# A change to a kernel

A Trainium2 kernel in raw Bass. Each change is traced through the code before it is run; then its result is given, and at the end why.

## The inputs

From the reference program:

~~~python
kernel_name = 'mk_decoder_postln_d1_seqx_r4_7f9eba'
~~~

The reference program's inputs, by name, type and shape:

~~~text
x: float32 [32, 112, 256]
ctx_1024: float32 [32, 375, 256]
mask_BxSxS2_ff0: float32 [32, 112, 375]
L0_attn_norm1_w: float32 [256]
L0_attn_in_proj_w: float32 [1064, 256]
L0_attn_conv_w: float32 [544, 1, 4]
L0_attn_conv_b: float32 [544]
L0_attn_A_param: float32 [8, 16]
L0_attn_dt_bias: float32 [8]
L0_attn_D_skip: float32 [8]
L0_attn_out_proj_w: float32 [256, 512]
L0_attn_out_proj_b: float32 [256]
L0_attn_norm2_w: float32 [256]
L0_attn_fc1_w: float32 [1024, 256]
L0_attn_fc1_b: float32 [1024]
L0_attn_fc2_w: float32 [256, 1024]
L0_attn_fc2_b: float32 [256]
L0_xattn_ln_g: float32 [256]
L0_xattn_ln_b: float32 [256]
L0_xattn_cln_g: float32 [256]
L0_xattn_cln_b: float32 [256]
L0_xattn_Wq: float32 [256, 1024]
L0_xattn_Wkv: float32 [256, 128]
L0_xattn_Wout: float32 [1024, 256]
L0_xattn_W1: float32 [256, 2048]
L0_xattn_W2: float32 [1024, 256]
L0_ffn_w1: float32 [1024, 256]
L0_ffn_b1: float32 [1024]
L0_ffn_w2: float32 [256, 1024]
L0_ffn_b2: float32 [256]
~~~

## The kernel

This version passes the check below. Parts that the changes do not touch are left out, as marked.

~~~python
from contextlib import ExitStack
import numpy as np
import concourse.bass as bass
from concourse import mybir
FP32 = mybir.dt.float32
INT32 = mybir.dt.int32
FP16 = mybir.dt.float16
FP8 = mybir.dt.float8e4
ALU = mybir.AluOpType
ACT = mybir.ActivationFunctionType
B, S, D = 32, 112, 256
J = 375
GB = 4
NG = B // GB
T = GB * S
KD = D // 128
# ... lines 17 to 20 left out
Q = 16
NQ = S // Q
HALF = Q // 2
HG = HM // 2
HID = 4 * D
KH = HID // 128
HA, DH = 16, 64
KA = HA * DH // 128
JT, JP = 3, 125
MAGIC = float(0x5F3759DF)
RMS_EPS, LN_EPS, BC_EPS = 1e-6, 1e-5, 1e-6
XR = 3
# ... lines 33 to 35 left out
    def __init__(self, sem, per, first=0, apart=None):
        self.sem, self.per, self.first, self.apart = sem, per, first, apart
    def value(self, i, k):
        return i * self.per + (k + self.first)
def hold(eng, count, i, k=0, apart=None):
    v = count.value(i, k)
    if isinstance(v, int) and v <= 0:
        return
    eng.wait_ge(count.sem, v)
    if apart is not None:
        eng.sem_inc(apart, 1)
# ... lines 47 to 65 left out
        self.nc, self.at = nc, at
# ... lines 67 to 71 left out
def mixer(nc, ctx0, PS, ident, i_in, x_dram, xm_dram, bc_roots, w):
    sb = Arena(nc, SCAN_AT)
# ... lines 74 to 103 left out
    sb = Arena(nc, MIXED_AT)
    w_out = sb("w_out", [128, KI, D])
    ua = sb("m_u", [128, KI, T])
    X = sb("m_X", [S, XR, GB, D])
    bo = sb("bo", [S, D])
    bf2 = sb("bf2", [S, D])
    xs = sb("m_xs", [S, GB, D])
# ... lines 111 to 122 left out
    def count(name, per):
        return Count(ctx0.enter_context(nc.semaphore(name)), per)
# ... lines 125 to 185 left out
    def bank(n):
        return PS[:, n, :]
# ... lines 188 to 193 left out
    def token(i, b):
# ... lines 195 to 209 left out
        for dst, src in ((cols[:, 0:26 + HG], w["cols"]), (w_in[:, :, 0:dt_bc], w["w_in"][:, :, 0:dt_bc]), (cw[:, :, :], w["cw"])):
# ... lines 211 to 215 left out
        for dst, src in ((w_out[:, :, :], w["w_out"]), (bo[:, :], w["bo"]), (fc1[:, :, :], w["fc1"]), (fc2[:, :, :], w["fc2"]), (bf2[:, :], w["bf2"])):
# ... lines 217 to 235 left out
    def tensor(pe, column_means):
# ... lines 237 to 288 left out
        def scan(i):
# ... lines 290 to 302 left out
            for b in range(GB):
# ... lines 304 to 307 left out
                for j in range(NQ):
                    rows, at = (j + 1) * Q, slice(j * HG * Q, (j + 1) * HG * Q)
                    for c in range(2):
                        for g in range(2):
                            part = slice(64 * g, 64 * g + 64)
# ... lines 313 to 351 left out
        def down(i, b0=0, b1=GB):
# ... lines 353 to 416 left out
    def scalar(act):
# ... lines 418 to 487 left out
        def heads(i, part):
# ... lines 489 to 491 left out
            for n in range(2 * part, 2 * part + 2):
                c, h = divmod(n, HG)
                act.activation(Lm[:, c, :, h, :], Lp[:, c, :].rearrange("p (k l) -> p k l", l=Q), ACT.Copy,
                               scale=hmask[:, h:h + 1]).then_inc(a_Lm.sem, 1)
# ... lines 496 to 565 left out
    def vector(dve, mean_weights, centred):
        def roots(i):
            sums, v, y, t = st[:, 0:8], st[:, 8:28], rr[:, :], st[:, 28:48]
# ... lines 569 to 679 left out
        def scan(i):
            def gate(b):
# ... lines 682 to 702 left out
        def result_b(i):
            def ready(b):
# ... lines 705 to 774 left out
        def result_half(c):
# ... lines 776 to 778 left out
            dve.tensor_tensor(dst, bank(4 + c)[0:S, :].rearrange("p (b d) -> p b d", d=D), dst, ALU.add).then_inc(b_s.sem, 1)
# ... lines 780 to 787 left out
    def gpsimd(pool):
# ... lines 789 to 816 left out
        def right(i):
# ... lines 818 to 825 left out
            pool.tensor_tensor(Ej[:, :, :, :], f_lo, f_hi[:, 0:1].to_broadcast([128, 2, GB, NQ - 1]), ALU.mult).then_inc(a_R.sem, 1)
# ... lines 827 to 829 left out
            pool.tensor_tensor(Ej[:, :, :, :], Ej[:, :, :, :], Xj[:, :, :, :], ALU.add).then_inc(a_R.sem, 1)
# ... lines 831 to 842 left out
            for j in range(1, NQ):
# ... lines 844 to 851 left out
                pool.tensor_tensor(Rb[:, :, :, j * S:j * S + m], r1[:, :, :, 0:m], r2[:, :, :, 0:m], ALU.add).then_inc(a_R.sem, 1)
                n += 1
                pool.wait_ge(a_R.sem, a_R.value(i, n))
        def residuals_b(i):
            pool.wait_ge(b_nv.sem, b_nv.value(i, b_nv.per))
            for c in range(2):
                dst = x1[:, i % XR, 2 * c:2 * c + 2, :]
                pool.tensor_tensor(dst, dst, X[:, i % XR, 2 * c:2 * c + 2, :], ALU.add).then_inc(b_r.sem, 1)
                pool.wait_ge(b_r.sem, b_r.value(i, 2 * c + 1))
                pool.tensor_tensor(dst, dst, bf2[:, :].unsqueeze(1).to_broadcast([S, 2, D]), ALU.add).then_inc(b_r.sem, 1)
# ... lines 862 to 878 left out
ROWS = 128
NP = HA // 2 * S // ROWS
STEPS = GB * NP
U = 2 * STEPS
NV = 4
NB = 2
SLOT = 4
# ... lines 886 to 894 stand in the diff
TH = GH * S
# ... lines 896 to 915 stand in the diff
    for n in range(QUERIES, KA):
        at[n - QUERIES, "X"].append(("query", n))
    return at
def schedule_first(at):
    first = {place: [piece for piece in at[place] if piece[0] not in ("gate", "value")] for place in at}
    tiles = [(kind, f) for f in range(KH) for kind in ("gate", "value")]
# ... lines 922 to 927 stand in the diff
AT_FIRST = schedule_first(AT)
START = [("token", 0), ("token", 1), ("mlp", 0), ("mlp", 1), ("query", 0), ("mlp", 2), ("query", 1), ("mlp", 3), ("query", 2),
# ... lines 930 to 936 left out
    if piece[0] in ("gate", "value"):
# ... lines 938 to 947 left out
        self.first, n0 = self.places([("start",) + x for x in STARTED] + [x for x in opening if x not in BEHIND])
        self.body, self.per = self.places(body)
        self.last, _ = self.places([x for x in body if x not in AHEAD])
        self.base = [n0[k] - self.per[k] for k in range(SEATS)]
    def places(self, order):
        n, at = [0] * SEATS, {}
# ... lines 954 to 967 left out
def norm_stats(dve, i, src, bn, mv, done, width, k0=0, ready=lambda b: None):
    for b in range(width):
        ready(b)
        dve.bn_stats(bn[:, b, :], src(b)).then_inc(done.sem, 1)
    for b in range(width):
        dve.wait_ge(done.sem, done.value(i, k0 + b + 1))
        dve.bn_aggr(mv[:, b, :], bn[:, b, :]).then_inc(done.sem, 1)
def norm_root(dve, i, mv, st, done, width, k0=0):
    v, y, t = st[:, 0:width], st[:, width:2 * width], st[:, 2 * width:3 * width]
    dve.wait_ge(done.sem, done.value(i, k0 + 2 * width))
    dve.tensor_scalar(v, mv[:, 0:width, 1], LN_EPS, None, ALU.add).then_inc(done.sem, 1)
    dve.wait_ge(done.sem, done.value(i, k0 + 2 * width + 1))
    rsqrt(dve, v, y, t, done, i, k0 + 2 * width + 1)
def norm_apply(dve, src, dst, mv, st, done, width):
    y = st[:, width:2 * width]
    for b in range(width):
        dve.tensor_scalar(dst(b), src(b), mv[:, b, 0:1], y[:, b:b + 1], ALU.subtract, ALU.mult).then_inc(done.sem, 1)
def attention(nc, ctx0, PS, apart, ident, xm_dram, ctx_dram, ctx_turned, roots_dram, mask_dram, out_dram, w):
    sb = Arena(nc, ARENA_AT)
# ... lines 987 to 992 left out
    kvb = sb("x_kvb", [128, 1])
    cgm = sb("x_cgm", [128, KD])
    wkv = sb("x_wkv", [128, KD, 2 * DH])
    X = sb("X", [S, XB, GB, D])
    wq = sb("x_wq", [128, KD, HA * DH])
    fb2 = sb("f_b2", [S, D])
    fw2q = sb("f_w2q", [128, KH, D], FP8)
    fb2q = sb("f_b2q", [S, D], FP16)
    xs = sb("x_xs", [S, GB, D])
    xn = sb("x_xn", [128, KD, T])
    qT = sb("x_qT", [128, GB, KA * S])
    ff = sb("x_ff", [128, KH, T])
# ... lines 1005 to 1027 stand in the diff
    assert sb.at <= ARENA_END
    def count(name, per, first=0):
        return Count(ctx0.enter_context(nc.semaphore(name)), per, first, apart)
# ... lines 1031 to 1041 left out
    s_q = count("f_q", 0)
    l_cx = count("x_lcx", 16 * GB)
# ... lines 1044 to 1049 stand in the diff
    w_mean = count("w_mean", 0)
    w_done = count("w_done", 0)
    l_mk = [count(f"x_lmk{n}", 16 * STEPS // SLOT) for n in range(SLOT)]
# ... lines 1053 to 1058 left out
    c_v = count("c_v", GB)
    h_s = count("h_s", U)
    h_m = count("h_m", U)
    h_e = count("h_e", U)
# ... lines 1063 to 1072 stand in the diff
    f_out = count("f_out", 16, 1)
    t_o = count("t_o", KD)
    t_oT = count("t_oT", KD)
    t_bk = count("t_bk", 1)
    t_so = count("t_so", 1)
    t_ln = count("t_ln", HLN)
    t_ft = count("t_ft", 1)
    t_fx = count("t_fx", 1)
# ... lines 1081 to 1083 left out
    t_s = count("t_s", 1)
    t_fl = count("t_fl", HLN)
    t_out = count("t_out", 16)
    def bank(n):
        return PS[:, n, :]
    def token(ap, i, b):
# ... lines 1090 to 1095 left out
    def filled(eng, it, piece):
        k, n = seats.before(it, piece)
        eng.wait_ge(full[k].sem, n + 1)
        return bank(MISC[k]), free[k].sem
    def emptied(eng, it, piece):
        k, n = seats.before(it, piece)
        eng.wait_ge(free[k].sem, n + 1)
    def back(i, p, n):
# ... lines 1104 to 1109 stand in the diff
        return slice(GH * h, GH * h + GH)
    def end_bank(h, c):
# ... lines 1112 to 1131 left out
    def centred(dve):
# ... lines 1133 to 1136 left out
        dve.tensor_copy(kvb[:, :], bank(4)[:, 2 * DH:2 * DH + 1]).then_inc(w_done.sem, 1)
    def sync(sp, mlp):
        def masks(i, p):
# ... lines 1140 to 1142 left out
            sp.dma_start(mk[:, p % SLOT, :], src).then_inc(l_mk[p % SLOT].sem, 16)
        def contexts(i, b):
            sp.dma_start(cx[:, :, :], ctx_dram[i * GB + b, :, :].rearrange("(p t) d -> p t d", p=JP)).then_inc(l_cx.sem, 16)
        def turned_in(i, b):
            sp.dma_start(cT[:, :, :], ctx_turned[i * GB + b, :, :].rearrange("(k p) j -> p k j", p=128)).then_inc(l_ct.sem, 16)
# ... lines 1148 to 1157 stand in the diff
        def roots_in(i, b):
            sp.wait_ge(l_rs.sem, l_rs.value(i, 16 * (b + 1)))
            sp.dma_start(rb[:, :], roots_dram[:, :].rearrange("p t -> (p t)").unsqueeze(0).to_broadcast([128, J])).then_inc(l_rb.sem, 16)
        def tokens_in(i):
# ... lines 1162 to 1174 stand in the diff
                    tokens_out(LAST)
                if first and p == MLP_NORM + 4:
# ... lines 1177 to 1195 left out
                if r == NP - 1:
                    values_in(g, n)
            if not first:
# ... lines 1199 to 1205 stand in the diff
        contexts(0, 0)
        scanned()
# ... lines 1208 to 1211 left out
        for dst, src in ((fw2[:, :, :], w["f_w2"]), (fb2[:, :], w["f_b2"])):
# ... lines 1213 to 1221 left out
        values_in(0, 0)
        group(0, first=True)
# ... lines 1224 to 1233 stand in the diff
        pool.wait_ge(l_w2.sem, 2 * 16)
        pool.tensor_scalar(w2[:, :, :], w2[:, :, :], 0.5, None, ALU.mult).then_inc(s_half.sem, 1)
    def tensor(pe, mlp):
        def scores(i, p):
            b, r = divmod(p, NP)
            for n in range(2) if p == 0 else (p + 1,) if p < NP else ():
# ... lines 1240 to 1271 stand in the diff
                emptied(pe, it - 1, ("value", KH - 1))
                to, _ = vacant(pe, it, ("out", c, 3))
            if c == 0 and n == 2:
                pe.wait_ge(o_c.sem, o_c.value(it, 0))
# ... lines 1276 to 1283 stand in the diff
            to, done = vacant(pe, it, piece)
            for k in range(KD):
                last = pe.matmul(to[:, 0:T], weights[:, k, at:at + 128], moving[:, k, :], start=(k == 0), stop=(k == KD - 1))
            last.then_inc(done, 1)
        def tokens(it, piece, src):
            to, done = vacant(pe, it, piece)
            k = piece[-1]
            for b in range(GB):
                last = pe.transpose(to[:, b * S:(b + 1) * S], src[:, b, k * 128:(k + 1) * 128], ident[0:S, 0:S])
            last.then_inc(done, 1)
        def part(it, piece):
# ... lines 1295 to 1297 left out
            elif kind == "back":
# ... lines 1299 to 1301 left out
                to, done = vacant(pe, it, piece)
# ... lines 1303 to 1318 left out
            elif kind == "value":
                up_tile(it, piece, w1, n * 128, xn)
# ... lines 1321 to 1327 stand in the diff
                        emptied(pe, it, ("ftoken", k))
                up_tile(it, piece, fw1, n * 128, fxn)
            elif kind == "down":
# ... lines 1331 to 1333 left out
                to, done = vacant(pe, it, piece)
# ... lines 1335 to 1339 left out
            elif kind == "kv":
                pe.wait_ge(c_ln.sem, c_ln.value(held_by(it, n), CLN * (n + 1)))
                to, done = vacant(pe, it, piece)
                for k in range(KD):
                    last = pe.matmul(to[:, 0:J], wkv[:, k, :], cT[:, k, :], start=(k == 0), stop=(k == KD - 1))
# ... lines 1345 to 1359 stand in the diff
                    if p == MLP_DOWN[2]:
                        emptied(pe, -1, ("kv", 0))
# ... lines 1362 to 1364 left out
        def end_out(h, c, k0, k1):
# ... lines 1366 to 1368 left out
            elif h == 1 and k0 == 0:
                if c == 0:
                    pe.wait_ge(t_oT.sem, t_oT.value(0, KD))
                else:
                    emptied(pe, NG - 1, ("down", 1))
            if k0 == KH:
# ... lines 1375 to 1381 stand in the diff
        def end_back(h):
            pe.wait_ge(t_oT.sem, t_oT.value(h, KD))
            if h == 0:
                emptied(pe, NG - 1, ("down", 0))
            else:
                pe.wait_ge(t_fx.sem, t_fx.value(0, 1))
            for b in range(GH):
                for c in range(KD):
                    at = b * D + c * 128
                    last = pe.transpose(bank(6)[0:S, at:at + 128], oT[:, c, (GH * h + b) * S:(GH * h + b + 1) * S], ident[:, :])
            last.then_inc(t_bk.sem, 1)
        def end_turn(h):
            to = bank((6, 5)[h])
            pe.wait_ge(t_ln.sem, t_ln.value(h, HLN))
# ... lines 1396 to 1402 stand in the diff
                pe.wait_ge(t_fx.sem, t_fx.value(h, 1))
# ... lines 1404 to 1411 stand in the diff
                    last = pe.matmul(bank(n % 4)[:, 0:TH], fw1[:, k, n * 128:(n + 1) * 128], half(fxn[:, k, :], h), start=(k == 0), stop=(k == KD - 1))
                last.then_inc(t_up.sem, 1)
        def end_down(h):
            pe.wait_ge(t_hq.sem, t_hq.value(h, KH))
            if h == 0:
                pe.wait_ge(o_c.sem, o_c.value(NG, 0))
            for b in range(GH):
                at = (GH * h + b) * S
                for k in range(KH):
                    last = pe.matmul(bank((4, 7)[h])[0:S, b * D:(b + 1) * D], hq[:, k, at:at + S], fw2q[:, k, :], start=(k == 0), stop=(k == KH - 1))
            last.then_inc(t_dn.sem, 1)
        def early(p):
            if p == 23:
                end_out(0, 0, 0, KH)
            elif p == 24:
                end_out(0, 0, KH, KH + KA)
# ... lines 1428 to 1441 left out
        for piece in START:
# ... lines 1443 to 1449 left out
        group(0, first=True)
# ... lines 1451 to 1453 left out
        pe.wait_ge(s_q.sem, 2)
# ... lines 1455 to 1489 stand in the diff
                filled(act, i - 1, ("out", KD - 1, 3))
# ... lines 1491 to 1497 stand in the diff
                src, done = filled(act, it, piece)
                if it >= 0:
                    emptied(act, it, ("value", KH - 1))
                act.activation(xn[:, n, :], src[:, 0:T], ACT.Identity, scale=ln_g[:, n:n + 1], bias=ln_b[:, n:n + 1]).then_inc(done, 1)
            elif kind == "query":
# ... lines 1503 to 1505 left out
                act.activation(qT[:, :, n * S:(n + 1) * S], src[:, 0:T].rearrange("p (b s) -> p b s", s=S), ACT.Copy,
                               scale=float(DH) ** -0.5).then_inc(done, 1)
            elif kind == "gate":
# ... lines 1509 to 1513 left out
                act.activation(th[:, n % 2, :], src[:, 0:T], ACT.Tanh, scale=0.5).then_inc(x_th.sem, 1)
            elif kind == "ftoken":
                src, done = filled(act, it, piece)
                act.activation(fxn[:, n, :], src[:, 0:T], ACT.Copy).then_inc(done, 1)
            elif kind == "up":
# ... lines 1519 to 1521 left out
                act.activation(hq[:, n, :], src[:, 0:T], ACT.Relu, bias=fb1[:, n:n + 1], saturate=False).then_inc(done, 1)
            elif kind == "kv":
# ... lines 1524 to 1526 left out
                act.wait_ge(c_v.sem, c_v.value(held_by(it, n), n + 1))
                act.activation(kT[DH:2 * DH, n % 2, :], src[0:DH, 0:J], ACT.Identity, bias=kvb[0:DH, :]).then_inc(done, 1)
            elif kind == "out" and n == 3:
# ... lines 1530 to 1532 left out
                act.activation(oT[:, piece[1], :], src[:, 0:T], ACT.Copy).then_inc(done, 1)
        def parts(it, p, slot, first, last):
            for piece in (AT_FIRST if first else AT)[p, slot]:
                if not (first and piece in BEHIND) and not (last and piece in AHEAD):
# ... lines 1537 to 1547 stand in the diff
                    end_out(0, p - (STEPS - 2))
        def end_out(h, c):
# ... lines 1550 to 1552 left out
            act.activation(half(oT[:, c, :], h), end_bank(h, c), ACT.Copy).then_inc(t_oT.sem, 1)
        def end_turned(h):
            act.wait_ge(t_ft.sem, t_ft.value(h, 1))
            act.activation(half(fxn[:, :, :], h), bank((6, 5)[h])[:, 0:KD * TH].rearrange("p (k t) -> p k t", k=KD), ACT.Copy).then_inc(t_fx.sem, 1)
        def end_up(h, n0, n1):
            for n in range(n0, n1):
                if h == 0 and n == 0:
                    filled(act, NG - 1, ("down", 1))
                act.wait_ge(t_up.sem, t_up.value(h, n + 1))
                act.activation(half(hq[:, n, :], h), bank(n % 4)[:, 0:TH], ACT.Relu, bias=fb1[:, n:n + 1], saturate=False).then_inc(t_hq.sem, 1)
        act.wait_ge(l_kv.sem, 2 * 16)
        act.wait_ge(w_done.sem, KD + 1)
        for piece in START:
            if piece[0] == "mlp":
                mlp(piece[1])
            else:
                part(-1, piece)
        group(0, first=True)
        act.wait_ge(l_up.sem, 2 * 16)
# ... lines 1572 to 1586 stand in the diff
        x_bn, c_bn, o_bn, f_bn = (bn[:, GB * n:GB * n + GB, :] for n in range(4))
        x_mv, c_mv, o_mv, f_mv = (mv[:, GB * n:GB * n + GB, :] for n in range(4))
        x_st, c_st, o_st, f_st = (st[:, 16 * n:16 * n + 12] for n in range(4))
        def highest(i, p):
            k = 2 * (p % SLOT)
            dve.wait_ge(l_mk[p % SLOT].sem, l_mk[p % SLOT].value(i, 16 * (p // SLOT + 1)))
            for e in range(2):
# ... lines 1594 to 1608 stand in the diff
                dve.wait_ge(l_cx.sem, l_cx.value(i, 16 * (b + 1)))
                norm_stats(dve, i, lambda t: cx[:, t, :], c_bn[0:JP], c_mv[0:JP], c_ln, JT, CLN * b)
# ... lines 1611 to 1617 left out
        def tokens_norm(it, stage):
            i = it + 1
            if stage == 0:
                dve.wait_ge(l_x[i % XB].sem, l_x[i % XB].value(i // XB + 1, 0))
# ... lines 1622 to 1628 left out
        def result_norm(i, stage):
            if stage == 0:
                norm_stats(dve, i, lambda b: so[:, b, :], o_bn[0:S], o_mv[0:S], o_ln, GB, ready=lambda b: dve.wait_ge(o_s.sem, o_s.value(i, b // 2 + 1)))
            elif stage == 1:
# ... lines 1633 to 1653 stand in the diff
                emptied(dve, it, ("gate", n))
# ... lines 1655 to 1670 stand in the diff
            elif kind == "down":
                i = it - 1
                src, done = filled(dve, it, piece)
# ... lines 1674 to 1708 stand in the diff
                    part(it, piece)
        def group(it, first=False, last=False):
            for p in range(STEPS):
# ... lines 1712 to 1717 stand in the diff
                at = TOKENS_FIRST if first else TOKENS
# ... lines 1719 to 1728 left out
                if first and p == 5:
                    dve.wait_ge(l_down.sem, 2 * 16)
                    dve.tensor_copy(fw2q[:, :, :], fw2, saturate=False).then_inc(s_q.sem, 1)
                    dve.tensor_copy(fb2q[:, :], fb2[:, :]).then_inc(s_q.sem, 1)
                    dve.wait_ge(s_q.sem, 2)
                parts(it, p, "X", first, last)
                parts(it, p, "Y", first, last)
                if not first and p in RESULT:
# ... lines 1737 to 1743 stand in the diff
        tokens_norm(-1, 0)
# ... lines 1745 to 1755 left out
        group(0, first=True)
# ... lines 1757 to 1772 stand in the diff
    bc_roots = nc.dram_tensor("bc_roots", (S, 2 * GB), FP32, kind="Internal").ap()
    roots = nc.dram_tensor("context_roots", (JP, JT), FP32, kind="Internal").ap()
    with ExitStack() as ctx:
        ident = ctx.enter_context(nc.sbuf_tensor("ident", [128, 128], FP32))
        i_in = ctx.enter_context(nc.semaphore("i_in"))
        apart = ctx.enter_context(nc.semaphore("waits_apart"))
        ctx.enter_context(nc.sbuf_tensor("arena", [128, ARENA_END - ARENA_AT], mybir.dt.int8))
# ... lines 1780 to 1799 left out
def lay_out(inp):
# ... lines 1801 to 1806 left out
    def rows(a):
# ... lines 1808 to 1844 left out
def kernel(**inputs):
# ... lines 1846 to 1855 left out
    turned = given("context_turned", context.transpose(0, 2, 1))
# ... lines 1857 to 1862 left out
~~~

## The check

Each version is built for the chip and then run in the instruction-level simulator with its race detector on. The run must end, and the outputs must be finite and agree with the reference within bounds. A version can fail by a data race, a semaphore race, a deadlock, NaN or inf, wrong values, a read of memory that it has not written, or a refusal by the build. The simulator fills memory that was never written with NaN and refuses most reads of bytes that still belong to an earlier tile.

## Change 1, to the kernel above

~~~diff
--- before.py
+++ after.py
@@ -886,9 +886,15 @@
 MISC = (6, 7, 5)
 SEATS = len(MISC)
 XB = 2
-RESULT, TOKENS, TOKENS_FIRST, FINAL = (10, 11, 12), (20, 21, 22), (16, 17, 20), {STEPS - 2: (0,), STEPS - 1: (1, 2)}
+RESULT, TOKENS, TOKENS_FIRST, FINAL = (12, 13, 16), (20, 23, 24), (16, 17, 20), {STEPS - 2: (0,), STEPS - 1: (1, 2)}
+BLK = 32
+RB = ROWS // BLK
+JC = 3
+JW = RB * JC * BLK
+LAG = 5
+PARTS = RB * RB
 CONTEXT = (0, 1, 4)
-VPARTS = DH // 32 * (ROWS // 32)
+VPARTS = DH // BLK * RB
 CROOT = 2 * JT + 1 + RSQRT
 CLN = CROOT + KD
 GH = GB // 2
@@ -896,20 +902,18 @@
 HLN = 3 * GH + 1 + RSQRT
 def schedule():
     at = {(p, s): [] for p in range(STEPS) for s in "XY"}
-    for c in range(KD):
-        for n in range(4):
-            at[4 * c + n + (1 if c or n >= 2 else 0), "Y"].append(("out", c, n))
+    for n, p in enumerate(OUT_AT):
+        at[p, "Y"].append(("out", n // 4, n % 4))
     for n, s in enumerate("XY"):
-        at[9, s].append(("back", n))
+        at[11, s].append(("back", n))
+        at[17, s].append(("ftoken", n))
+        at[25 + n, "Y"].append(("down", n))
+        at[26, s].append(("token", n))
     for f in range(KH):
-        at[W1_AT + f, "X"].append(("gate", f))
-        at[W1_AT + f, "Y"].append(("value", f))
-    for n, s in enumerate("XY"):
-        at[18, s].append(("ftoken", n))
-        at[24, s].append(("token", n))
-        at[25, s].append(("down", n))
+        at[GATE_AT[f], "X"].append(("gate", f))
+        at[VALUE_AT[f], "Y"].append(("value", f))
     for n in range(KH):
-        at[20 + n // 2, "XY"[n % 2]].append(("up", n))
+        at[UP_AT[n], "Y"].append(("up", n))
     for b in range(GB):
         at[(b - 1) % GB * NP + NP - 2, "X"].insert(0, ("kv", b))
     at[STEPS - 1, "Y"] += [("query", n) for n in range(QUERIES)]
@@ -922,6 +926,9 @@
     for n, piece in enumerate(tiles):
         first[W1_AT + n * 7 // 8, "Y"].append(piece)
     return first
+OUT_AT = (0, 3, 5, 6, 7, 8, 9, 10)
+GATE_AT, VALUE_AT = (9, 11, 13, 14, 15, 16, 17, 20), (10, 12, 13, 14, 16, 17, 19, 21)
+UP_AT = (18, 19, 20, 21, 22, 23, 23, 24)
 W1_AT = 10
 QUERIES = 3
 AT = schedule()
@@ -1005,23 +1012,23 @@
     cT = sb("x_cT", [128, KD, J])
     rb = sb("x_rb", [128, J])
     kT = sb("x_kT", [128, 2, J])
-    vT = sb("x_vT", [128, JT, ROWS])
-    va = sb("x_va", [JP, 2, JT, DH])
+    vT = sb("x_vT", [128, JW])
+    va = sb("x_va", [128, 2, JC, DH])
     mk = sb("x_mk", [ROWS, SLOT, J])
-    pr = sb("x_pr", [ROWS, 2 * SLOT, J])
+    pr = sb("x_pr", [ROWS, 2 * SLOT, JW])
     mx = sb("x_mx", [ROWS, 2 * SLOT])
     sums = sb("x_sum", [ROWS, 2 * SLOT])
     rc = sb("x_rc", [ROWS, 2 * SLOT])
-    pT = sb("x_pT", [JP, 2 * 2 * NV, JT, ROWS])
-    OT = sb("x_OT", [128, 2, GB, KA * S])
+    blocks = [sb(f"x_blk{n}", [ROWS, JW * 2 * width]) for n, width in enumerate((NV, NP - NV))]
+    pT = sb("x_pT", [128, JW * 2 * NV])
+    OT = [sb("x_OT0", [128, GB, KA * S])]
     w1 = sb("x_w1", [128, KD, 2 * HID])
     th = sb("x_th", [128, 2, T])
     hq = sb("f_hq", [128, KH, T], FP8)
     oT = sb("x_oT", [128, KD, T])
     fxn = sb("f_xn", [128, KD, T])
     so = sb("x_so", [S, GB, D])
-    x2 = sb("f_x2", [S, GB, D])
-    fs = sb("f_so", [S, GB, D])
+    OT.append(sb("x_OT1", [128, GB, KA * S]))
     wo = sb("x_wo", [128, KA, D])
     w2 = sb("x_w2", [128, KH, D])
     fw1 = sb("f_w1", [128, KD, HID])
@@ -1044,6 +1051,7 @@
     l_ct = count("x_lct", 16 * GB)
     l_va = [count(f"x_lva{n}", VPARTS * 16 * GB // 2) for n in range(2)]
     c_t = count("c_t", GB)
+    l_pt = count("x_lpt", 16 * PARTS * NB * GB)
     l_rs = count("x_lrs", 16 * GB)
     l_rb = count("x_lrb", 16 * GB)
     w_col = count("w_col", 0)
@@ -1063,10 +1071,10 @@
     h_r = count("h_r", STEPS)
     h_n = count("h_n", U)
     h_t = count("h_t", U)
-    h_c = count("h_c", U)
     h_o = count("h_o", NB * GB)
     o_c = count("o_c", 2 * GB)
     o_s = count("o_s", 2)
+    o_ff = count("o_ff", 1)
     o_ln = count("o_ln", LN)
     f_s = count("f_s", 2, 1)
     f_ln = count("f_ln", LN)
@@ -1104,6 +1112,8 @@
         return (i, p - n) if p >= n else (i - 1, p - n + STEPS)
     def batch(p):
         return p // NP * NB + p % NP // NV
+    def width_of(n):
+        return 2 * (NV if n % 2 == 0 else NP - NV)
     def half(ap, h):
         return ap[..., h * TH:(h + 1) * TH]
     def pair_of(h):
@@ -1148,10 +1158,21 @@
         def values_in(i, b):
             sp.wait_ge(c_t.sem, c_t.value(i, b + 1))
             hold(sp, h_o, i, NB * (b - 1))
-            for k in range(DH // 32):
-                for q in range(ROWS // 32):
-                    n = min(32, JP - 32 * q)
-                    sp.dma_start(va[32 * q:32 * q + n, b % 2, :, 32 * k:32 * k + 32], vT[32 * k:32 * k + n, :, 32 * q:32 * q + 32]).then_inc(l_va[b % 2].sem, 16)
+            for k in range(DH // BLK):
+                for q in range(RB):
+                    sp.dma_start(va[BLK * q:BLK * q + BLK, b % 2, :, BLK * k:BLK * k + BLK],
+                                 vT[BLK * k:BLK * k + BLK, q * JC * BLK:(q + 1) * JC * BLK].rearrange("p (t d) -> p t d", d=BLK)).then_inc(l_va[b % 2].sem, 16)
+        def turned_across(i, p):
+            if p % NP not in (NV - 1, NP - 1):
+                return
+            n = batch(p)
+            part = JC * BLK * width_of(n)
+            sp.wait_ge(h_t.sem, h_t.value(i, 2 * p + 2))
+            hold(sp, h_o, i, n)
+            for r in range(RB):
+                for q in range(RB):
+                    sp.dma_start(pT[BLK * q:BLK * q + BLK, r * part:(r + 1) * part],
+                                 blocks[n % 2][BLK * r:BLK * r + BLK, q * part:(q + 1) * part]).then_inc(l_pt.sem, 16)
         def roots_out(i, b):
             sp.wait_ge(c_ln.sem, c_ln.value(i, CLN * b + CROOT))
             sp.dma_start(roots_dram[:, :], st[0:JP, 16 + JT:16 + 2 * JT]).then_inc(l_rs.sem, 16)
@@ -1162,13 +1183,15 @@
             sp.dma_start(X[:, i % XB, :, :], xm_dram[i * GB:(i + 1) * GB, :, :].rearrange("b s d -> s b d")).then_inc(l_x[i % XB].sem, 16)
         def group(it, first=False, last=False):
             for p in range(STEPS):
-                if p == 12 and not first and not last:
+                if p == 13 and not first and not last:
                     sp.wait_ge(o_s.sem, o_s.value(it, 0))
                     tokens_in(it + 1)
                 if p + 3 < STEPS:
                     masks(it, p + 3)
                 elif not last:
                     masks(it + 1, p + 3 - STEPS)
+                if p >= 3 or not first:
+                    turned_across(*back(it, p, 3))
                 if first and p == 3:
                     tokens_out(LAST - 1)
                 if first and p == MLP_NORM + 2:
@@ -1199,7 +1222,7 @@
                 result(it - 1)
         def result(i):
             sp.wait_ge(f_ln.sem, f_ln.value(i, LN))
-            sp.dma_start(out_dram[i * GB:(i + 1) * GB, :, :].rearrange("b s d -> s b d"), fs[:, :, :]).then_inc(f_out.sem, 16)
+            sp.dma_start(out_dram[i * GB:(i + 1) * GB, :, :].rearrange("b s d -> s b d"), so[:, :, :]).then_inc(f_out.sem, 16)
         tokens_out, stored, scanned, mixed = mlp
         stored(0)
         tokens_in(0)
@@ -1224,10 +1247,11 @@
         for it in range(1, NG - 1):
             group(it)
         group(NG - 1, last=True)
+        turned_across(NG - 1, STEPS - 1)
         for h in range(2):
             b0 = (NG - 1) * GB + GH * h
             sp.wait_ge(t_fl.sem, t_fl.value(h, HLN))
-            sp.dma_start(out_dram[b0:b0 + GH, :, :].rearrange("b s d -> s b d"), fs[:, pair_of(h), :]).then_inc(t_out.sem, 16)
+            sp.dma_start(out_dram[b0:b0 + GH, :, :].rearrange("b s d -> s b d"), xs[:, pair_of(h), :]).then_inc(t_out.sem, 16)
         sp.wait_ge(f_out.sem, f_out.value(NG - 1, 0))
         sp.wait_ge(t_out.sem, t_out.value(2, 0))
     def gpsimd(pool):
@@ -1240,32 +1264,27 @@
                 emptied(pe, i - 1 if n < QUERIES or i == 0 else i, ("query", n))
             if r == 0:
                 emptied(pe, made_in(i, b), ("kv", b))
-            hold(pe, h_m, i, 2 * p)
+            hold(pe, h_m, i, 2 * p - 2)
             for e in range(2):
                 rows = slice(DH * e, DH * e + DH)
-                pe.matmul(bank(e)[:, 0:J], qT[rows, b, r * ROWS:(r + 1) * ROWS], kT[rows, b % 2, :], start=True, stop=True).then_inc(h_s.sem, 1)
-        def turn(i, p):
-            for e in range(2):
-                pe.wait_ge(h_n.sem, h_n.value(i, 2 * p + e + 1))
-                hold(pe, h_c, i, 2 * p + e - 1)
-                for t in range(JT):
-                    last = pe.transpose(bank(2 + e)[0:JP, t * ROWS:(t + 1) * ROWS], pr[:, 2 * (p % SLOT) + e, t * JP:(t + 1) * JP], ident[:, :])
-                last.then_inc(h_t.sem, 1)
+                pe.matmul(bank(2 * (p % 2) + e)[:, 0:J], qT[rows, b, r * ROWS:(r + 1) * ROWS], kT[rows, b % 2, :], start=True, stop=True).then_inc(h_s.sem, 1)
         def times_v(i, p):
             b, r = divmod(p, NP)
             if r not in (NV - 1, NP - 1):
                 return
-            pe.wait_ge(h_c.sem, h_c.value(i, 2 * p + 2))
+            m = batch(p)
+            pe.wait_ge(l_pt.sem, l_pt.value(i, 16 * PARTS * (m + 1)))
             if r == NV - 1:
                 pe.wait_ge(l_va[b % 2].sem, l_va[b % 2].value(i, VPARTS * 16 * (b // 2 + 1)))
                 hold(pe, o_c, i, 2 * b)
             else:
                 pe.wait_ge(o_c.sem, o_c.value(i, 2 * b + 1))
-            n, k = r % NV + 1, 2 * NV * (batch(p) % 2)
-            for t in range(JT):
+            n = r % NV + 1
+            turned = pT[:, 0:JW * width_of(m)].rearrange("p (r t w b) -> p r t w b", r=RB, t=JC, b=BLK)
+            for t in range(JC):
                 for e in range(2):
-                    last = pe.matmul(bank(4)[DH * e:DH * e + DH, 0:n * ROWS], va[:, b % 2, t, :], pT[:, k + e:k + 2 * n:2, t, :],
-                                     start=(t == 0), stop=(t == JT - 1))
+                    last = pe.matmul(bank(4)[DH * e:DH * e + DH, 0:n * ROWS], va[:, b % 2, t, :], turned[:, :, t, e::2, :].rearrange("p r n b -> p n r b"),
+                                     start=(t == 0), stop=(t == JC - 1))
             last.then_inc(h_o.sem, 1)
         def out_part(it, c, n):
             if n == 0:
@@ -1276,8 +1295,10 @@
             to = bank(MISC[2])
             for m in range(4 * n, 4 * n + 4):
                 k, at = m % KA, slice(c * 128, (c + 1) * 128)
-                lhs, rhs = (w2[:, k, at], ff[:, k, :]) if m < KH else (wo[:, k, at], OT[:, (it - 1) % 2, :, k * S:(k + 1) * S])
+                lhs, rhs = (w2[:, k, at], ff[:, k, :]) if m < KH else (wo[:, k, at], OT[(it - 1) % 2][:, :, k * S:(k + 1) * S])
                 last = pe.matmul(to[:, 0:T], lhs, rhs, start=(m == 0), stop=(m == KA + KH - 1))
+            if c == KD - 1 and n == 1:
+                last.then_inc(o_ff.sem, 1)
             if n == 3:
                 last.then_inc(full[2].sem, 1)
         def up_tile(it, piece, weights, at, moving):
@@ -1321,7 +1342,7 @@
             elif kind == "ftoken":
                 if n == 0:
                     pe.wait_ge(o_ln.sem, o_ln.value(it - 1, LN))
-                tokens(it, piece, x2)
+                tokens(it, piece, so)
             elif kind == "up":
                 if n == 0:
                     for k in range(KD):
@@ -1345,15 +1366,11 @@
                 last.then_inc(done, 1)
         def group(it, first=False, last=False):
             for p in range(STEPS):
-                if p == 0 and not first:
-                    turn(*back(it, p, 2))
                 scores(it, p)
                 if first and p == 6:
                     result_taken(LAST)
-                if p >= 3 or not first:
-                    times_v(*back(it, p, 3))
-                if p >= 2 or (p == 1 and not first):
-                    turn(*back(it, p, 2))
+                if p >= LAG or not first:
+                    times_v(*back(it, p, LAG))
                 parts(it, p, "X", first, last)
                 parts(it, p, "Y", first, last)
                 if first and p in MLP_DOWN:
@@ -1375,7 +1392,7 @@
                 pe.wait_ge(o_c.sem, o_c.value(NG - 1, 2 * GH * (h + 1)))
             for m in range(k0, k1):
                 k, at = m % KA, slice(c * 128, (c + 1) * 128)
-                lhs, rhs = (w2[:, k, at], half(ff[:, k, :], h)) if m < KH else (wo[:, k, at], OT[:, (NG - 1) % 2, pair_of(h), k * S:(k + 1) * S])
+                lhs, rhs = (w2[:, k, at], half(ff[:, k, :], h)) if m < KH else (wo[:, k, at], OT[(NG - 1) % 2][:, pair_of(h), k * S:(k + 1) * S])
                 last = pe.matmul(end_bank(h, c), lhs, rhs, start=(m == 0), stop=(m == KA + KH - 1))
             if k1 == KA + KH:
                 last.then_inc(t_o.sem, 1)
@@ -1396,7 +1413,7 @@
             for k in range(KD):
                 for b in range(GH):
                     at = k * TH + b * S
-                    last = pe.transpose(to[:, at:at + S], x2[:, GH * h + b, k * 128:(k + 1) * 128], ident[0:S, 0:S])
+                    last = pe.transpose(to[:, at:at + S], xs[:, GH * h + b, k * 128:(k + 1) * 128], ident[0:S, 0:S])
             last.then_inc(t_ft.sem, 1)
         def end_up(h, n0, n1):
             if n0 == 0:
@@ -1404,8 +1421,6 @@
             for n in range(n0, n1):
                 if h == 0 and n == 0:
                     pe.wait_ge(h_m.sem, h_m.value(NG - 1, U))
-                if h == 0 and n == 2:
-                    pe.wait_ge(h_c.sem, h_c.value(NG - 1, U))
                 if KH * h + n >= 4:
                     pe.wait_ge(t_hq.sem, t_hq.value(h, n - 3))
                 for k in range(KD):
@@ -1455,35 +1470,29 @@
         for it in range(1, NG - 1):
             group(it)
         group(NG - 1, last=True)
-        times_v(NG - 1, STEPS - 3)
-        turn(NG - 1, STEPS - 2)
         end_out(1, 1, 0, KH)
-        times_v(NG - 1, STEPS - 2)
-        turn(NG - 1, STEPS - 1)
+        times_v(NG - 1, STEPS - 4)
+        end_turn(0)
+        end_up(0, 0, KH)
+        end_down(0)
         times_v(NG - 1, STEPS - 1)
-        end_turn(0)
-        end_up(0, 0, 2)
         for c in range(KD):
             end_out(1, c, KH, KH + KA)
         end_back(1)
-        end_up(0, 2, KH)
-        end_down(0)
         end_turn(1)
         end_up(1, 0, KH)
         end_down(1)
     def scalar(act, mlp):
-        def copies(i, p):
-            for e in range(2):
-                u = 2 * p + e
-                act.wait_ge(h_t.sem, h_t.value(i, u + 1))
-                if e == 0 and p % NP % NV == 0:
-                    hold(act, h_o, i, batch(p) - 1)
-                act.activation(pT[:, 2 * NV * (batch(p) % 2) + 2 * (p % NP % NV) + e, :, :].rearrange("p t s -> p (t s)"), bank(2 + e)[0:JP, 0:JT * ROWS], ACT.Copy).then_inc(h_c.sem, 1)
         def exps(i, p):
             for e in range(2):
                 k = 2 * (p % SLOT) + e
                 act.wait_ge(h_m.sem, h_m.value(i, 2 * p + e + 1))
-                act.activation(pr[:, k, :], pr[:, k, :], ACT.Exp, scale=-1.0, bias=mx[:, k:k + 1], accum_out=sums[:, k:k + 1]).then_inc(h_e.sem, 1)
+                act.activation(pr[:, k, 0:J], pr[:, k, 0:J], ACT.Exp, scale=-1.0, bias=mx[:, k:k + 1], accum_out=sums[:, k:k + 1]).then_inc(h_e.sem, 1)
+        def scaled(i, p):
+            k = 2 * (p % SLOT)
+            act.wait_ge(h_r.sem, h_r.value(i, p + 1))
+            for e in range(2):
+                act.activation(pr[:, k + e, 0:J], pr[:, k + e, 0:J], ACT.Copy, scale=rc[:, k + e:k + e + 1]).then_inc(h_n.sem, 1)
         def heads_out(i, p):
             b, r = divmod(p, NP)
             if r == 3 and b == 0 and i >= 2:
@@ -1491,7 +1500,7 @@
             if r in (3, NP - 1):
                 at, n = (0, 4 * ROWS) if r == 3 else (4 * ROWS, (NP - 4) * ROWS)
                 act.wait_ge(h_o.sem, h_o.value(i, batch(p) + 1))
-                act.activation(OT[:, i % 2, b, at:at + n], bank(4)[:, 0:n], ACT.Copy).then_inc(o_c.sem, 1)
+                act.activation(OT[i % 2][:, b, at:at + n], bank(4)[:, 0:n], ACT.Copy).then_inc(o_c.sem, 1)
         def part(it, piece):
             kind, n = piece[0], piece[-1]
             if kind == "token":
@@ -1537,11 +1546,11 @@
                     part(it, piece)
         def group(it, first=False, last=False):
             for p in range(STEPS):
-                if p >= 3 or not first:
-                    heads_out(*back(it, p, 3))
-                if p >= 2 or not first:
-                    copies(*back(it, p, 2))
                 exps(it, p)
+                if p >= 1 or not first:
+                    scaled(*back(it, p, 1))
+                if p >= LAG or not first:
+                    heads_out(*back(it, p, LAG))
                 parts(it, p, "X", first, last)
                 parts(it, p, "Y", first, last)
                 if last and p >= STEPS - 2:
@@ -1572,15 +1581,13 @@
         for it in range(1, NG - 1):
             group(it)
         group(NG - 1, last=True)
-        for p in (STEPS - 2, STEPS - 1):
-            heads_out(NG - 1, p - 1)
-            copies(NG - 1, p)
+        scaled(NG - 1, STEPS - 1)
+        heads_out(NG - 1, STEPS - 4)
+        end_turned(0)
+        end_up(0, 0, KH)
         heads_out(NG - 1, STEPS - 1)
-        end_turned(0)
-        end_up(0, 0, 2)
         for c in range(KD):
             end_out(1, c)
-        end_up(0, 2, KH)
         end_turned(1)
         end_up(1, 0, KH)
     def vector(dve, mlp):
@@ -1594,15 +1601,21 @@
                 u = 2 * p + e
                 dve.wait_ge(h_s.sem, h_s.value(i, u + 1))
                 hold(dve, h_t, i, u + 1 - 2 * SLOT)
-                dve.tensor_tensor_reduce(pr[:, k + e, :], bank(e)[:, 0:J], mk[:, p % SLOT, :], -1.0, 3.0e38, ALU.add, ALU.min,
+                dve.tensor_tensor_reduce(pr[:, k + e, 0:J], bank(2 * (p % 2) + e)[:, 0:J], mk[:, p % SLOT, :], -1.0, 3.0e38, ALU.add, ALU.min,
                                          mx[:, k + e:k + e + 1]).then_inc(h_m.sem, 1)
         def divide(i, p):
             k = 2 * (p % SLOT)
             dve.wait_ge(h_e.sem, h_e.value(i, 2 * p + 2))
             dve.reciprocal(rc[:, k:k + 2], sums[:, k:k + 2]).then_inc(h_r.sem, 1)
-            dve.wait_ge(h_r.sem, h_r.value(i, p + 1))
+        def turn(i, p):
+            n, r = batch(p), p % NP
+            w = width_of(n)
+            if r in (0, NV):
+                hold(dve, l_pt, i, 16 * PARTS * (n - 1))
+            to = blocks[n % 2][:, :].rearrange("p (c w b) -> p c w b", w=w, b=BLK)
             for e in range(2):
-                dve.tensor_scalar(pr[:, k + e, :], pr[:, k + e, :], rc[:, k + e:k + e + 1], None, ALU.mult).then_inc(h_n.sem, 1)
+                dve.wait_ge(h_n.sem, h_n.value(i, 2 * p + e + 1))
+                dve.transpose(to[:, :, 2 * (r % NV) + e, :], pr[:, 2 * (p % SLOT) + e, :].rearrange("p (c b) -> p c b", b=BLK)).then_inc(h_t.sem, 1)
         def context_norm(it, b, stage):
             i = held_by(it, b)
             if stage == 0:
@@ -1633,21 +1646,21 @@
                 norm_root(dve, i, o_mv[0:S], o_st[0:S], o_ln, GB)
             else:
                 hold(dve, f_s, i, 0)
-                norm_apply(dve, lambda b: so[:, b, :], lambda b: x2[:, b, :], o_mv[0:S], o_st[0:S], o_ln, GB)
+                norm_apply(dve, lambda b: so[:, b, :], lambda b: so[:, b, :], o_mv[0:S], o_st[0:S], o_ln, GB)
         def final_norm(i, stage):
             if stage == 0:
-                norm_stats(dve, i, lambda b: fs[:, b, :], f_bn[0:S], f_mv[0:S], f_ln, GB, ready=lambda b: dve.wait_ge(f_s.sem, f_s.value(i, b // 2 + 1)))
+                norm_stats(dve, i, lambda b: so[:, b, :], f_bn[0:S], f_mv[0:S], f_ln, GB, ready=lambda b: dve.wait_ge(f_s.sem, f_s.value(i, b // 2 + 1)))
             elif stage == 1:
                 norm_root(dve, i, f_mv[0:S], f_st[0:S], f_ln, GB)
             else:
-                norm_apply(dve, lambda b: fs[:, b, :], lambda b: fs[:, b, :], f_mv[0:S], f_st[0:S], f_ln, GB)
+                norm_apply(dve, lambda b: so[:, b, :], lambda b: so[:, b, :], f_mv[0:S], f_st[0:S], f_ln, GB)
         def part(it, piece):
             kind, n = piece[0], piece[-1]
             if kind == "gate":
                 dve.wait_ge(x_th.sem, x_th.value(it, n + 1))
                 src, done = filled(dve, it, piece)
                 if n == 0 and it >= 1:
-                    filled(dve, it, ("out", KD - 1, 3))
+                    dve.wait_ge(o_ff.sem, o_ff.value(it, 0))
                 dve.scalar_tensor_tensor(out=ff[:, n, :], in0=th[:, n % 2, :], scalar=1.0, in1=src[:, 0:T], op0=ALU.add, op1=ALU.mult).then_inc(done, 1)
             elif kind == "value":
                 src, done = filled(dve, it, piece)
@@ -1655,16 +1668,18 @@
                 dve.tensor_tensor(ff[:, n, :], ff[:, n, :], src[:, 0:T], ALU.mult).then_inc(done, 1)
             elif kind == "kv":
                 src, _ = filled(dve, it, piece)
-                dve.tensor_scalar(vT[DH:2 * DH, :, 0:JP], src[DH:2 * DH, 0:J].rearrange("p (t q) -> p t q", q=JP), kvb[DH:2 * DH, :], None, ALU.add).then_inc(c_v.sem, 1)
+                dve.tensor_scalar(vT[DH:2 * DH, 0:J], src[DH:2 * DH, 0:J], kvb[DH:2 * DH, :], None, ALU.add).then_inc(c_v.sem, 1)
                 dve.wait_ge(c_v.sem, c_v.value(held_by(it, n), n + 1))
                 last = n - 1 if n > 0 else GB - 1
                 if held_by(it, n) > 0 or n > 0:
                     at = held_by(it, n) if n > 0 else held_by(it, n) - 1
                     dve.wait_ge(l_va[last % 2].sem, l_va[last % 2].value(at, VPARTS * 16 * (last // 2 + 1)))
-                dve.transpose(vT[0:DH, :, :].rearrange("p t q -> p (t q)"), vT[DH:2 * DH, :, :].rearrange("p t q -> p (t q)")).then_inc(c_t.sem, 1)
+                dve.transpose(vT[0:DH, :], vT[DH:2 * DH, :]).then_inc(c_t.sem, 1)
             elif kind == "back":
                 i = it - 1
                 src, done = filled(dve, it, piece)
+                if n == 0:
+                    hold(dve, f_out, i)
                 dve.tensor_tensor(so[:, 2 * n:2 * n + 2, :], src[0:S, :].rearrange("p (b d) -> p b d", d=D), X[:, i % XB, 2 * n:2 * n + 2, :], ALU.add).then_inc(done, 1)
                 emptied(dve, it, piece)
                 dve.sem_inc(o_s.sem, 1)
@@ -1674,35 +1689,30 @@
                 o = oq[:, 2 * n:2 * n + 2, :]
                 dve.tensor_tensor(o, src[0:S, :].rearrange("p (b d) -> p b d", d=D), fb2q[:, :].unsqueeze(1).to_broadcast([S, 2, D]), ALU.add).then_inc(done, 1)
                 emptied(dve, it, piece)
-                if n == 0:
-                    hold(dve, f_out, i)
-                dve.tensor_tensor(fs[:, 2 * n:2 * n + 2, :], o, x2[:, 2 * n:2 * n + 2, :], ALU.add).then_inc(f_s.sem, 1)
+                dve.tensor_tensor(so[:, 2 * n:2 * n + 2, :], o, so[:, 2 * n:2 * n + 2, :], ALU.add).then_inc(f_s.sem, 1)
         def end_back(h):
             dve.wait_ge(t_bk.sem, t_bk.value(h, 1))
-            dve.tensor_tensor(so[:, pair_of(h), :], bank(6)[0:S, :].rearrange("p (b d) -> p b d", d=D), X[:, (NG - 1) % XB, pair_of(h), :], ALU.add).then_inc(t_so.sem, 1)
+            dve.tensor_tensor(xs[:, pair_of(h), :], bank(6)[0:S, :].rearrange("p (b d) -> p b d", d=D), X[:, (NG - 1) % XB, pair_of(h), :], ALU.add).then_inc(t_so.sem, 1)
             dve.wait_ge(t_so.sem, t_so.value(h, 1))
         def end_norm(h, stage):
             bn_h, mv_h, st_h = o_bn[0:S, pair_of(h), :], o_mv[0:S, pair_of(h), :], o_st[0:S, 6 * h:6 * h + 6]
             if stage == 0:
-                norm_stats(dve, h, lambda b: so[:, GH * h + b, :], bn_h, mv_h, t_ln, GH)
+                norm_stats(dve, h, lambda b: xs[:, GH * h + b, :], bn_h, mv_h, t_ln, GH)
             elif stage == 1:
                 norm_root(dve, h, mv_h, st_h, t_ln, GH)
             else:
-                hold(dve, f_s, NG - 1, 0)
-                norm_apply(dve, lambda b: so[:, GH * h + b, :], lambda b: x2[:, GH * h + b, :], mv_h, st_h, t_ln, GH)
+                norm_apply(dve, lambda b: xs[:, GH * h + b, :], lambda b: xs[:, GH * h + b, :], mv_h, st_h, t_ln, GH)
         def end_down(h):
             dve.wait_ge(t_dn.sem, t_dn.value(h, 1))
-            if h == 0:
-                hold(dve, f_out, NG - 1)
             o = oq[:, pair_of(h), :]
             dve.tensor_tensor(o, bank((4, 7)[h])[0:S, :].rearrange("p (b d) -> p b d", d=D), fb2q[:, :].unsqueeze(1).to_broadcast([S, GH, D]), ALU.add).then_inc(t_s.sem, 1)
             dve.wait_ge(t_s.sem, t_s.value(2 * h, 1))
-            dve.tensor_tensor(fs[:, pair_of(h), :], o, x2[:, pair_of(h), :], ALU.add).then_inc(t_s.sem, 1)
+            dve.tensor_tensor(xs[:, pair_of(h), :], o, xs[:, pair_of(h), :], ALU.add).then_inc(t_s.sem, 1)
             dve.wait_ge(t_s.sem, t_s.value(2 * h, 2))
             bn_h, mv_h, st_h = f_bn[0:S, pair_of(h), :], f_mv[0:S, pair_of(h), :], f_st[0:S, 6 * h:6 * h + 6]
-            norm_stats(dve, h, lambda b: fs[:, GH * h + b, :], bn_h, mv_h, t_fl, GH)
+            norm_stats(dve, h, lambda b: xs[:, GH * h + b, :], bn_h, mv_h, t_fl, GH)
             norm_root(dve, h, mv_h, st_h, t_fl, GH)
-            norm_apply(dve, lambda b: fs[:, GH * h + b, :], lambda b: fs[:, GH * h + b, :], mv_h, st_h, t_fl, GH)
+            norm_apply(dve, lambda b: xs[:, GH * h + b, :], lambda b: xs[:, GH * h + b, :], mv_h, st_h, t_fl, GH)
         def parts(it, p, slot, first, last):
             for piece in (AT_FIRST if first else AT)[p, slot]:
                 if not (first and piece in BEHIND) and not (last and piece in AHEAD):
@@ -1712,6 +1722,8 @@
                 highest(it, p)
                 if p >= 1 or not first:
                     divide(*back(it, p, 1))
+                if p >= 2 or not first:
+                    turn(*back(it, p, 2))
                 b, r = divmod(p, NP)
                 if r in CONTEXT and not (last and b == GB - 1) and not (first and p == 0):
                     context_norm(it, (b + 1) % GB, CONTEXT.index(r))
@@ -1737,7 +1749,8 @@
                     result_norm(it - 1, RESULT.index(p))
                 for stage in FINAL.get(p, ()) if not first else ():
                     final_norm(it - 1, stage)
-        dve.memset(vT[DH:2 * DH, :, JP:ROWS], 0.0)
+        dve.memset(vT[DH:2 * DH, J:JW], 0.0)
+        dve.memset(pr[:, :, J:JW], 0.0)
         dve.sem_inc(f_s.sem, f_s.first)
         dve.sem_inc(f_out.sem, f_out.first)
         scaled_last, results, roots_result, normed_result, result_half, result_mean = mlp
@@ -1757,16 +1770,18 @@
         for it in range(1, NG - 1):
             group(it)
         group(NG - 1, last=True)
+        turn(NG - 1, STEPS - 2)
         end_back(0)
+        divide(NG - 1, STEPS - 1)
         end_norm(0, 0)
-        divide(NG - 1, STEPS - 1)
+        turn(NG - 1, STEPS - 1)
         end_norm(0, 1)
         end_norm(0, 2)
+        end_down(0)
         end_back(1)
         for stage in range(3):
             end_norm(1, stage)
-        for h in range(2):
-            end_down(h)
+        end_down(1)
     return sync, tensor, scalar, vector, gpsimd, early_loads, column_means, mean_weights, centred
 def program(nc, x, ctx_dram, ctx_turned, mask_dram, w, out):
     xm = nc.dram_tensor("x_mixed", (B, S, D), FP32, kind="Internal").ap()
~~~

### Trace

1. Hunks in order.
- Constants: RESULT, TOKENS; BLK=32, RB=4, JC=3, JW=384, LAG=5, PARTS=16; VPARTS stays 8.
- `schedule`: out, back, ftoken, down, token, gate, value and up move, by OUT_AT, GATE_AT, VALUE_AT, UP_AT.
- Buffers: vT, va, pr padded to 384; two `blocks`; one smaller pT; OT split; x2 and fs removed.
- Semaphores: l_pt and o_ff added, h_c removed; `width_of` added.
- SP: `values_in` reshaped, `turned_across` added, token load at p=13, output from so or xs.
- PE: scores use banks 0 to 3; `turn` removed; `times_v` reads pT by blocks with LAG 5; o_ff; ftoken reads so; tail reordered.
- ACT: `copies` removed, `scaled` added, heads_out at LAG, tail reordered.
- DVE: `turn` by 32x32 transposes, gate waits o_ff, vT flat, so used in place, tail in xs and reordered.

2. Space. S=112, so NP=7 and STEPS=28. In words: blocks +3072+2304, pT 6144 to 3072, pr +72, x2 and fs -2048. Net +328 words, 1312 bytes per partition. Left-out buffers and ARENA_END prevent a total. w1 to so move down by 1208 words; overlap with the mixer's arenas rests on left-out lines.

3. Are the key indices consistent? `turn` puts pr[32r+i, 32c+k] at blocks[32r+k, c, w, i]. The copy, with c=3q+t, puts it at pT[32q+k, r, t, w, i], so the key is 96q+32t+k. `values_in` puts V[32k+d, 32(3q+t)+a] at va[32q+a, t, 32k+d]: the same key. The matmul order `p n r b` gives column 128n+32r+b. Sizes: w=8 gives part 768 and 3072 in all; w=6 gives 576 and 2304. The Trainium skill's VectorE page gives the DVE transpose as independent 32x32 blocks, which is the form used. Keys 375 to 383 are zero through the memsets of pr and vT. The layout agrees.

4. Can blocks or pT be overwritten early? DVE writes batch n after l_pt reaches 256(n-1), so batch n-2 has been copied. SP issues batch n after h_o reaches n, so PE has finished batch n-1, having first waited for its whole 256. Batch n's increments cannot meet an earlier batch's wait. For n=0 of group i the values are 2048i-256 and 8i. Closed by `hold(dve, l_pt, ...)` and `hold(sp, h_o, i, n)`.

5. Softmax chain. scores(p) waits h_m 2p-2, which covers p-2 on banks 2(p%2)+e. At p=2 it waits 2, at p=27 it waits 52. scaled waits h_r, which follows h_e. highest waits for h_t of p-4 before it refills the slot. For rc, DVE waits h_n of p-4 in `turn` before divide(p). Bank 2 at p=1 of the first group against mixer reads is left out.

6. Steady pipeline. Step 3 is turned by DVE at p=5, sent by SP at p=6, multiplied at PE p=8. Step 6 is sent at SP p=9, after h_o 1 from PE p=8, and multiplied at p=11. Step 27 is sent at the next group's p=2 and multiplied at p=4; ACT copies it at p=4, before `("out",0,2)` at p=5 waits `o_c.value(it,0)`. No cycle.

7. Does gate 0 overwrite ff too soon? OUT_AT places out(1,1), the last reader of ff, at p=8, and its last matmul increments o_ff. Gate 0 at p=9 waits for `it`, and group `it` supplies the `it`-th increment. Closed.

8. Is so free in place? back waits `f_out` 16i+1, the output of i-1. ftoken reads so before PE does down, and DVE waits for down before it rewrites so. final_norm waits f_s, and SP waits f_ln. In the tail xs has no further token pieces; DVE writes it after t_bk. Nothing is open there.

9. Tail, in queue order from the diff.
PE: `end_out(1, 1, 0, KH)`, `times_v(24)`, `end_turn(0)`, `end_up(0, 0, KH)`, `end_down(0)`, then `times_v(27)`.
ACT: `scaled(27)`, `heads_out(24)`, `end_turned(0)`, `end_up(0, 0, KH)`, then `heads_out(27)`.
DVE: turn(26), end_back(0), divide(27), end_norm(0,0), turn(27), end_norm(0,1..2), end_down(0).
SP: turned_across(27), which needs h_t 56 of the group and h_o 7.
times_v(24) gets its l_pt from the copy issued at SP p=27, so h_o reaches 63, and SP can issue batch 7's copies.

10. Is every wait in PE's `end_down(0)` met by work issued earlier? The body, which no hunk touches, has `pe.wait_ge(t_hq.sem, t_hq.value(h, KH))`, then `if h == 0: pe.wait_ge(o_c.sem, o_c.value(NG, 0))`. o_c is `count("o_c", 2 * GB)`, per 8, first 0, so with NG=8 the wait asks for 64. Increments come from heads_out at r=3 and r=6: two per b, eight per group, 64 over all groups. After `heads_out(24)` the count is 7*8+7=63. The 64th is from `heads_out(27)`.

11. Follow the 64th. `heads_out(27)` waits `h_o.value(NG-1, 8)`=64. h_o is raised only at the end of times_v; times_v(24) made it 63. The 64th belongs to `times_v(NG - 1, STEPS - 1)`, which stands after `end_down(0)` on PE. A semaphore wait blocks the issuing queue; the reorder window that the Trainium skill gives TensorE only pulls LDWEIGHTS ahead, while matmuls keep program order, so times_v(27) cannot pass it. Before the change, times_v(27) preceded end_down(0), so the same wait could be met.

12. Does another increment help? o_c is raised only in heads_out among the printed lines, and ACT passes end_up(0) but stops in heads_out(27). DVE stops at `t_dn.value(0, 1)`, and SP at t_fl. ACT, DVE and SP wait on PE, which waits for `o_c` 64 at 63.

13. Weighing. The cycle of `end_down(0)` on o_c 64, `heads_out(27)` on h_o 64 and `times_v(27)` behind `end_down(0)` holds on every schedule. The mixer's banks and arena overlap are only possible faults on left-out lines. The forecast is a hang in the tail of the last group.

Verdict before the run: it deadlocks (chance of passing: 3 in 100).

### Result

The version deadlocked.

~~~text
DeadlockException: Deadlock detected!
simulate(): machine quiescent with 61 timeline(s) still parked — deadlock:
  core 0 I-11483: parked on SemWait { wait: SyncWait { sync_type: semaphore, id: 201, ant_name: Some("h_o"), wait_mode: sem_ge_imm, wait_value: Some(64), wait_reg: None }, receive_overhead_ns: 8 }
  core 0 I-19182: parked on SemWait { wait: SyncWait { sync_type: semaphore, id: 218, ant_name: Some("t_dn"), wait_mode: sem_ge_imm, wait_value: Some(1), wait_reg: None }, receive_overhead_ns: 7 }
[cut]
~~~

## Trying a fix

Steps 10 and 11 found this fault. I-11483 waits for `h_o` 64, the wait of `heads_out(NG - 1, STEPS - 1)`; I-19182 waits for `t_dn` 1. The printed part of the cut message omits PE's `o_c` 64. PE must issue the last `times_v` before `end_down(0)`.

~~~diff
--- before.py
+++ after.py
@@ -1475,6 +1475,6 @@
         end_turn(0)
         end_up(0, 0, KH)
+        times_v(NG - 1, STEPS - 1)
         end_down(0)
-        times_v(NG - 1, STEPS - 1)
         for c in range(KD):
             end_out(1, c, KH, KH + KA)
~~~

PE raises `h_o` to 64, ACT copies bank 4 and raises `o_c` to 64, and `end_down(0)` may then overwrite bank 4. The last `times_v` needs `turned_across` and `turn(NG - 1, STEPS - 1)`, both ahead of SP's and DVE's tail waits. No count or space changes. The left-out `end_bank` and arena bounds, and a race in the reworked buffers that the hang hid, remain the risk, smaller than the evidence for this order. Chance of passing: 80 in 100.

The patched version passed the check.

The run confirms that moving `end_down(0)` behind the last `times_v` cures the deadlock; the patched version was not run on a chip. It gives up running that matmul block ahead of the last `times_v`. Giving the block another free bank would be another place to mend. The forecast's "both ahead of SP's and DVE's tail waits" is false for DVE: `turn(NG - 1, STEPS - 1)` follows `end_back(0)`, which waits for `t_bk`. It precedes the `t_dn` wait.

## Why change 1 failed

A wait for a count can be met only if no increment that it needs depends on work that stands behind it on the waiting queue. The rule comes from the code and the Trainium skill's TensorE page: matmuls keep program order, and only LDWEIGHTS are pulled ahead. Before the change, the last `times_v` stood ahead of `end_down(0)` on PE, so the wait for `o_c` 64, which keeps bank 4 safe, could be met. A chip would hang too (not run).

The trace in hindsight. The forecast was right, by the real cause. Steps 10 and 11 decided it and hold. Step 1 is false in one detail: `vT` was not padded to 384, since it already had 3 * 128 = 384 words per partition. Recounted: net space 328 words or 1312 bytes, `h_o` 63 after `times_v(24)`, `scores` waits 2 and 52, `l_pt` 2048 per group. The result settles the hang and the DVE stop on `t_dn`. The pass of the patched version leaves no fault that the check reports in the arena overlap and bank 2 at the start, which steps 2 and 5 left to omitted lines.

To carry over. When calls in a tail are reordered on one queue, recount every wait, those in unchanged callees included, and check that the producer chain of the last increment that it needs does not pass through a call now placed behind it on that queue.
